# A change to a kernel

A Trainium2 kernel in Tile. Each change is traced through the code before it is run; then its result is given, and at the end why.

## The inputs

From the reference program:

~~~python
kernel_name = 'mk_decoder_postln_d1_seqx_r8_986c12'
~~~

The reference program's inputs, by name, type and shape:

~~~text
x: float32 [8, 128, 512]
ctx_4096: float32 [8, 128, 512]
mask_BxSxS2_ff0: float32 [8, 128, 128]
L0_attn_w_qkv: float32 [1536, 512]
L0_attn_b_qkv: float32 [1536]
L0_attn_w_out: float32 [512, 512]
L0_attn_b_out: float32 [512]
L0_xattn_wq: float32 [512, 4096]
L0_xattn_wk: float32 [512, 1024]
L0_xattn_wv: float32 [512, 1024]
L0_xattn_wo: float32 [4096, 512]
L0_ffn_gate_w: float32 [512, 8]
L0_ffn_up_w: float32 [512, 1024]
L0_ffn_down_w: float32 [1024, 512]
L0_ffn_fc1_w: float32 [512, 256]
L0_ffn_fc2_w: float32 [256, 512]
L0_ffn_expert_w: float32 [256, 256]
L0_ffn_ln_gamma: float32 [512]
L0_ffn_ln_beta: float32 [512]
~~~

## The kernel

This version passes the check below.

~~~python
from contextlib import ExitStack
import numpy as np
import concourse.bass as bass
import concourse.tile as tile
from concourse import mybir
from concourse._compat import with_exitstack
F32 = mybir.dt.float32
F32R = mybir.dt.float32r
BF16 = mybir.dt.bfloat16
AF = mybir.ActivationFunctionType
ALU = mybir.AluOpType
PSUM = bass.MemoryType.PSUM
DRAM = bass.MemoryType.DRAM
P = 128
B, S, D = 8, 128, 512
NT = B * S
KC = D // P
NH, HD = 32, 16
NG, GH = 8, 4
EPS = 1e-5
def bc(ap, axis, n):
    v = ap.unsqueeze(axis)
    shape = list(v.shape)
    shape[axis] = n
    return v.broadcast_to(shape)
@with_exitstack
def decoder_layer(ctx: ExitStack, tc: tile.TileContext, a, out):
    nc = tc.nc
    const = ctx.enter_context(tc.tile_pool(name="const", bufs=1))
    stage = ctx.enter_context(tc.tile_pool(name="stage", bufs=4))
    act = ctx.enter_context(tc.tile_pool(name="act", bufs=4))
    tok = ctx.enter_context(tc.tile_pool(name="tok", bufs=9))
    small = ctx.enter_context(tc.tile_pool(name="small", bufs=4))
    dram = ctx.enter_context(tc.tile_pool(name="scratch", bufs=1, space=DRAM))
    ps = ctx.enter_context(tc.tile_pool(name="ps", bufs=1, space=PSUM))
    nc.scalar.preload_act_table_set("natural_log_exp_and_others")
    eps = const.tile([P, 1], F32, name="eps")
    nc.vector.memset(eps, EPS)
    def col(name, src, n):
        t = const.tile([P, n], F32, name=name)
        nc.sync.dma_start(out=t, in_=src)
        return t
    def row(pool, name, src):
        t = pool.tile([P, D], F32, name=name)
        nc.sync.dma_start(out=t, in_=src.partition_broadcast(P))
        return t
    def f(t):
        return t.bitcast(F32)
    def split(src, hi, lo, lo_eng=None):
        nc.scalar.copy(hi, src)
        (lo_eng or nc.vector).tensor_tensor(lo, src, f(hi), ALU.subtract)
    def load_split(src, hi, lo, lo_eng=None, shape=None):
        shape = list(shape or src.shape)
        r = stage.tile([P, 512], F32, tag="raw", name="raw")
        n = 1
        for s in shape[1:]:
            n *= s
        v = r[:, :n]
        if len(shape) == 3:
            v = v.rearrange("p (a b) -> p a b", a=shape[1])
        nc.sync.dma_start(out=v, in_=src)
        split(v, hi, lo, lo_eng or nc.gpsimd)
    def mm3(po, pairs):
        n = len(pairs)
        for i, ((wh, wl), (xh, xl)) in enumerate(pairs):
            nc.tensor.matmul(po, wh, xh, start=i == 0, stop=False)
            nc.tensor.matmul(po, wh, xl, start=False, stop=False)
            nc.tensor.matmul(po, wl, xh, start=False, stop=i == n - 1)
    def psum(tag, bufs, n=512):
        return ps.tile([P, n], F32, tag=tag, bufs=bufs, name=f"ps_{tag}")
    def feature_major(src, pool, tag, bufs, halves, hf):
        hi = pool.tile([P, KC, 512], F32R, tag=tag, bufs=bufs, name="xT_h")
        lo = pool.tile([P, KC, 512], F32R, tag=tag, bufs=bufs, name="xT_l")
        for kc in range(KC):
            load_split(
                src[kc * P : (kc + 1) * P, hf * 512 : (hf + 1) * 512],
                hi[:, kc, :],
                lo[:, kc, :],
                nc.vector,
            )
        halves.append((hi, lo))
    def rstd_of(mv, name):
        v = mv[:, 1:2]
        r = small.tile([P, 1], F32, tag="rs0", name=f"{name}_r0")
        nc.scalar.activation(r, v, AF.Ln, bias=eps)
        nc.scalar.activation(r, r, AF.Exp, scale=-0.5)
        ve = small.tile([P, 1], F32, tag="rs1", name=f"{name}_ve")
        nc.vector.tensor_scalar(ve, v, EPS, -0.5, ALU.add, ALU.mult)
        t = small.tile([P, 1], F32, tag="rs2", name=f"{name}_t")
        nc.vector.tensor_scalar(t, r, r, ve, ALU.mult, ALU.mult)
        o = small.tile([P, 1], F32, tag="rs3", name=f"{name}_r")
        nc.vector.tensor_scalar(o, t, 1.5, r, ALU.add, ALU.mult)
        return o
    def moments(src, name):
        st = small.tile([P, 6], F32, tag="bst", name=f"{name}_st")
        nc.vector.bn_stats(st, src)
        mv = small.tile([P, 2], F32, tag="bmv", name=f"{name}_mv")
        nc.vector.bn_aggr(mv, st)
        return mv[:, 0:1], rstd_of(mv, name)
    def layernorm(dst, src, name):
        mean, r = moments(src, name)
        nc.vector.tensor_scalar(dst, src, mean, r, ALU.subtract, ALU.mult)
    def transpose4(src, tag, bufs):
        pt = psum(tag, bufs)
        for c in range(4):
            nc.tensor.transpose(pt[:, c * P : (c + 1) * P], src[:, c * P : (c + 1) * P], ident)
        return pt.rearrange("p (c n) -> p c n", c=4)
    def transpose_split(src, hi, lo, tag, bufs):
        split(transpose4(src, tag, bufs), hi, lo)
    zero = const.tile([P, 256], BF16, name="zero")
    nc.vector.memset(zero, 0.0)
    pz = psum("w", 1)
    for _ in range(14):
        nc.tensor.matmul(pz[:, 0:256], zero[:, 0:P], zero, start=True, stop=True)
    kscr = dram.tile([NG, 2, P, 512], F32, name="kscr")
    vscr = dram.tile([B, S, NG * P], F32, name="vscr")
    qscr = dram.tile([4, 2, 2, P, 512], F32, name="qscr")
    sscr = dram.tile([4, 2, 2, P, 512], F32, name="sscr")
    def rope(sw, pq, cos, sin, dst):
        nc.scalar.copy(sw[0:64, :], pq[64:128, :])
        nc.scalar.copy(sw[64:128, :], pq[0:64, :])
        v = lambda x: x.rearrange("p (b n) -> p b n", b=4)
        nc.vector.tensor_tensor(v(dst), v(pq), bc(cos, 1, 4), ALU.mult)
        nc.gpsimd.tensor_tensor(v(sw), v(sw), bc(sin, 1, 4), ALU.mult)
        nc.vector.tensor_tensor(dst, dst, sw, ALU.add)
    saw = tc.alloc_tile_pool(name="saw", bufs=1, side="right")
    ce = tc.alloc_tile_pool(name="ce", bufs=1)
    with tc.tile_pool(name="kv", bufs=1) as kv:
        cT, WK, WV = [], [], []
        def load_wk(g):
            wh = kv.tile([P, KC, P], F32R, tag="wk", bufs=16, name="wk_h")
            wl = kv.tile([P, KC, P], F32R, tag="wk", bufs=16, name="wk_l")
            load_split(a["wk"][:, g * P : (g + 1) * P].rearrange("(kc p) n -> p kc n", p=P), wh, wl, nc.vector)
            WK.append((wh, wl))
        def load_wv(c):
            wh = kv.tile([P, KC, 512], F32R, tag="wv", bufs=4, name="wv_h")
            wl = kv.tile([P, KC, 512], F32R, tag="wv", bufs=4, name="wv_l")
            for kc in range(KC):
                load_split(a["wv"][kc * P : (kc + 1) * P, c * 512 : (c + 1) * 512],
                           wh[:, kc, :], wl[:, kc, :], nc.vector)
            WV.append((wh, wl))
        def k_unit(hf, g):
            wh, wl = WK[g]
            pk = psum("a", 2)
            mm3(pk, [((wh[:, kc, :], wl[:, kc, :]), (cT[hf][0][:, kc, :], cT[hf][1][:, kc, :])) for kc in range(KC)])
            t = kv.tile([P, 512], F32, tag="rope_t", bufs=2, name="rope_t")
            rope(kv.tile([P, 512], F32, tag="rope_s", bufs=2, name="rope_s"), pk, cos_k, sin_k, t)
            nc.sync.dma_start(out=kscr[g, hf], in_=t)
        def v_unit(b, c):
            wh, wl = WV[c]
            xh, xl = cT[b // 4]
            sl = slice((b % 4) * P, (b % 4 + 1) * P)
            pv = psum("a", 2)
            mm3(pv, [((xh[:, kc, sl], xl[:, kc, sl]), (wh[:, kc, :], wl[:, kc, :])) for kc in range(KC)])
            vs = kv.tile([P, 512], F32, tag="vs", bufs=3, name="vs")
            nc.scalar.copy(vs, pv)
            nc.sync.dma_start(out=vscr[b, :, c * 512 : (c + 1) * 512], in_=vs)
        load_wk(0)
        feature_major(a["ctxT"], kv, "ctx", 4, cT, 0)
        load_wk(1)
        cos_k = col("cos_k", a["c_cos_k"], S)
        sin_k = col("sin_k", a["c_sin_k"], S)
        load_wv(0)
        for g in range(2, 5):
            load_wk(g)
        load_wv(1)
        for g in range(5, NG):
            load_wk(g)
        feature_major(a["ctxT"], kv, "ctx", 4, cT, 1)
        k_unit(0, 0)
        for g in range(1, NG):
            k_unit(0, g)
            v_unit((g - 1) % 4, (g - 1) // 4)
        k_unit(1, 0)
        v_unit(3, 1)
        for g in range(1, NG):
            k_unit(1, g)
            v_unit(4 + (g - 1) % 4, (g - 1) // 4)
        v_unit(7, 1)
    cos_q = col("cos_q", a["c_cos_q"], S)
    sin_q = col("sin_q", a["c_sin_q"], S)
    ident = col("ident", a["c_ident"], P)
    x1T = []
    x1 = []
    sd = tc.alloc_tile_pool(name="sd", bufs=1, side="right", reuse_waits="tile")
    sa = tc.alloc_tile_pool(name="sa", bufs=1, reuse_waits="tile")
    xT = []
    wv_h = saw.tile([P, KC, 512], F32R, tag="wbig", bufs=2, name="wv_h")
    wv_l = saw.tile([P, KC, 512], F32R, tag="wbig", bufs=2, name="wv_l")
    for kc in range(KC):
        load_split(a["wqkvT"][kc * P : (kc + 1) * P, 2 * D : 3 * D], wv_h[:, kc, :], wv_l[:, kc, :])
    feature_major(a["xT"], act, "act", 4, xT, 0)
    feature_major(a["xT"], act, "act", 4, xT, 1)
    bq = col("bqk", a["b_qkv"][0 : 2 * D].rearrange("(t p) -> p t", p=P), 8)
    bv = row(saw, "bv", a["b_qkv"][2 * D : 3 * D])
    bo = row(sd, "bo", a["b_out"])
    W = {}
    def load_wqk(t):
        W[t] = []
        for j in range(2):
            wh = saw.tile([P, KC, P], F32R, tag="wqk", bufs=4, name="wqk_h")
            wl = saw.tile([P, KC, P], F32R, tag="wqk", bufs=4, name="wqk_l")
            c0 = j * D + t * P
            load_split(a["wqkvT"][:, c0 : c0 + P].rearrange("(kc p) n -> p kc n", p=P), wh, wl)
            W[t].append((wh, wl))
    load_wqk(0)
    NK = 2
    kS = []
    for i in range(NK):
        t = sa.tile([96, 16, 2 * S], F32R, name=f"kS{i}")
        nc.gpsimd.memset(f(t), 0.0)
        kS.append(t)
    def qk_unit(t, hf, j):
        wh, wl = W[t][j]
        pq = psum("a", 2)
        mm3(pq, [((wh[:, kc, :], wl[:, kc, :]), (xT[hf][0][:, kc, :], xT[hf][1][:, kc, :])) for kc in range(KC)])
        h = sa.tile([P, 512], F32R, tag="qk", bufs=4, name="qk_h")
        l = sa.tile([P, 512], F32R, tag="qk", bufs=4, name="qk_l")
        bcol = bq[:, j * 4 + t : j * 4 + t + 1]
        nc.scalar.activation(h, pq, AF.Identity, bias=bcol)
        nc.vector.scalar_tensor_tensor(l, pq, bcol, f(h), ALU.add, ALU.subtract)
        for z, x in enumerate((h, l)):
            nc.sync.dma_start(out=(sscr if j else qscr)[t, hf, z], in_=f(x))
    for j in range(2):
        qk_unit(0, 0, j)
    VW = 32
    V = sa.tile([P, B, NH * 18 + VW - 18], F32, name="V")
    nc.gpsimd.memset(V, 1.0)
    for b in range(B):
        xh, xl = xT[b // 4]
        sl = slice((b % 4) * P, (b % 4 + 1) * P)
        pv = psum("a", 2)
        mm3(pv, [((xh[:, kc, sl], xl[:, kc, sl]), (wv_h[:, kc, :], wv_l[:, kc, :])) for kc in range(KC)])
        v3 = lambda x: x.rearrange("p (h d) -> p h d", h=NH)
        nc.vector.tensor_tensor(v3(V[:, b, 0 : NH * 18])[:, :, 0:16], v3(pv), v3(bv), ALU.add)
    for j in range(2):
        qk_unit(0, 1, j)
    O = [tok.tile([P, D], F32, tag="tok", name="O") for _ in range(B)]
    units = [(t, b) for t in range(4) for b in range(B)]
    AL, QS, KS, PR, PT, OT, OS = {}, {}, {}, {}, {}, {}, {}
    AO = psum("o", 1)
    def load_stack(k):
        t, hf = k // 2, k % 2
        if hf == 0:
            AL[t] = sa.tile([P, 8, S], F32, tag="alibi", bufs=2, name="alibi")
            nc.sync.dma_start(out=AL[t], in_=a["c_alibi"][:, t * 8 : (t + 1) * 8, :])
        qs = sa.tile([96, 4, 512], F32R, tag="qs", bufs=2, name="qs")
        for blk, z in enumerate((0, 0, 1)):
            nc.sync.dma_start(
                out=f(qs)[blk * 32 : blk * 32 + 32],
                in_=qscr[t, hf, z].rearrange("(r j) n -> r j n", j=4))
        QS[t, hf] = qs
        ks = kS[k % NK]
        for blk, z in enumerate((0, 1, 0)):
            for s in range(2):
                p0 = blk * 32 + s * 16
                nc.sync.dma_start(
                    out=f(ks)[p0 : p0 + 16, :, s * S : (s + 1) * S],
                    in_=sscr[t, hf, z, s * 64 : s * 64 + 64].rearrange("(d j) (b n) -> d (j b) n", j=4, b=4))
        KS[t, hf] = ks
    def sA(n):
        t, b = units[n]
        qs, ks, al = QS[t, b // 4], KS[t, b // 4], AL[t]
        nm = small.tile([P, 8], F32, tag="nm", name="nm")
        ns = sa.tile([P, 8, S], F32, tag="ns", bufs=2, name="ns")
        for jj in range(2):
            pS = psum("s", 2)
            for j in range(2):
                nc.tensor.matmul(
                    pS[:, j * 256 : j * 256 + 256], qs[:, jj * 2 + j, (b % 4) * S : (b % 4 + 1) * S],
                    ks[:, (jj * 2 + j) * 4 + b % 4, :], start=True, stop=True)
            for h4 in range(4):
                h = jj * 4 + h4
                nc.vector.tensor_tensor_reduce(
                    ns[:, h, :], pS[:, h4 * S : (h4 + 1) * S], al[:, h, :],
                    -0.25, 3.0e38, ALU.add, ALU.min, nm[:, h : h + 1])
            hs = slice(jj * 4, jj * 4 + 4)
            nc.gpsimd.tensor_tensor(ns[:, hs, :], ns[:, hs, :], bc(nm[:, hs], 2, S), ALU.subtract)
            nc.scalar.activation(ns[:, hs, :], ns[:, hs, :], AF.Exp, scale=-1.0)
        PR[n] = ns
    def sB(n):
        pT = sa.tile([P, 8, S], F32, tag="pT", bufs=2, name="pT")
        for j in range(2):
            sl = slice(j * 4, j * 4 + 4)
            nc.scalar.copy(pT[:, sl, :], transpose4(PR[n][:, sl, :].rearrange("p h n -> p (h n)"), "t", 2))
        PT[n] = pT
    def sC(n):
        t, b = units[n]
        pO = AO[:, 0:256]
        for z in range(2):
            for j in range(4):
                h = z * 4 + j
                c0 = (t * 8 + h) * 18
                nc.tensor.matmul(pO[32 * j : 32 * j + 32, z * S : z * S + S], V[:, b, c0 : c0 + VW], PT[n][:, h, :],
                                 start=True, stop=True)
        oS = sa.tile([P, 256], F32, tag="oS", bufs=2, name="oS")
        nc.scalar.copy(oS, pO)
        OS[n] = oS
    def sE(n):
        t, b = units[n]
        pT = AO[:, 256:512]
        for z in range(2):
            nc.tensor.transpose(pT[:, z * S : z * S + S], OS[n][:, z * S : z * S + S], ident)
        o3 = pT.rearrange("p (h d) -> p h d", d=32)
        rc = small.tile([P, 8], F32, tag="rc", name="rc")
        nc.vector.reciprocal(rc, o3[:, :, 16])
        nc.vector.tensor_tensor(
            O[b][:, t * P : (t + 1) * P].rearrange("p (h d) -> p h d", d=16), o3[:, :, 0:16], bc(rc, 2, 16), ALU.mult)
    WOUT = []
    def load_wout():
        wh = saw.tile([P, KC, 512], F32R, tag="wbig", bufs=2, name="wout_h")
        wl = saw.tile([P, KC, 512], F32R, tag="wbig", bufs=2, name="wout_l")
        for kc in range(KC):
            load_split(a["woutT"][kc * P : (kc + 1) * P, :], wh[:, kc, :], wl[:, kc, :])
        WOUT.extend((wh, wl))
    RES = {}
    def sD0(b):
        res = sd.tile([P, D], F32, tag="res", bufs=2, name="res")
        nc.sync.dma_start(out=res, in_=a["x"][b])
        nc.gpsimd.tensor_tensor(res, res, bo, ALU.add)
        RES[b] = res
    def sD1(b):
        if b % 4 == 0:
            x1T.append((act.tile([P, KC, 512], F32R, tag="act", bufs=4, name="x1T_h"),
                        act.tile([P, KC, 512], F32R, tag="act", bufs=4, name="x1T_l")))
        oh = sd.tile([P, KC, P], F32R, tag="oth", bufs=1, name="oT_h")
        ol = sd.tile([P, KC, P], F32R, tag="otl", bufs=1, name="oT_l")
        transpose_split(O[b], oh, ol, "w", 1)
        OT[b] = oh, ol
    def sD2(b):
        oh, ol = OT[b]
        wh, wl = WOUT
        res = RES[b]
        po = psum("a", 2)
        mm3(po, [((oh[:, kc, :], ol[:, kc, :]), (wh[:, kc, :], wl[:, kc, :])) for kc in range(KC)])
        nc.vector.tensor_tensor(res, po, res, ALU.add)
        xb = tok.tile([P, D], F32, tag="tok", name="x1")
        layernorm(xb, res, "ln1")
        x1.append(xb)
    def sD3(b):
        sl = slice((b % 4) * P, (b % 4 + 1) * P)
        transpose_split(x1[b], x1T[b // 4][0][:, :, sl], x1T[b // 4][1][:, :, sl], "w", 1)
    NU = len(units)
    for k in range(NK):
        load_stack(k)
    def drain(n):
        if 0 <= n - 30 < B:
            sD3(n - 30)
        if 0 <= n - 28 < B:
            sD2(n - 28)
        if 0 <= n - 27 < B:
            sD1(n - 27)
        if 0 <= n - 26 < B:
            sD0(n - 26)
    NUC = NG * B
    POOLS = {"ce": ce}
    KINDS = {
        "wq0": ("ce", 4), "wq1": ("ca", 4), "k": ("ca", 3), "v": ("ca", 6), "ns": ("ca", 3), "pt": ("ca", 4),
        "ot": ("ca", 4), "rope_s": ("ca", 2), "q": ("ca", 10), "wo0": ("ca", 8), "fy": ("ca", 4), "fz": ("ca", 2),
        "wo1": ("cb", 8), "fx": ("cb", 10),
    }
    def ct(kind, name, shape=(P, 512), dtype=F32R):
        pool, n = KINDS[kind]
        return POOLS[pool].tile(list(shape), dtype, tag=kind, bufs=n, name=name)
    WQ = {}
    flip = [0]
    def lo_engine():
        flip[0] += 1
        return nc.vector if flip[0] % 2 and flip[0] < 24 else nc.gpsimd
    def load_wq(g, h):
        kind = "wq0" if h < 2 else "wq1"
        wh, wl = ct(kind, "wq_h", (P, KC, P)), ct(kind, "wq_l", (P, KC, P))
        c0 = (g * GH + h) * P
        load_split(a["wq"][:, c0 : c0 + P].rearrange("(kc p) n -> p kc n", p=P), wh, wl, lo_engine())
        WQ[g, h] = wh, wl
    for n in range(-1, NU + 2):
        if 0 <= n < NU:
            sB(n)
        if n + 1 < NU:
            sA(n + 1)
            t, b = units[n + 1]
            if b == 0 and t < 3:
                load_wqk(t + 1)
            if b == 0 and t == 2:
                load_wout()
            k = t * 2 + b // 4 + NK
            if b % 4 == 3 and k < 8:
                load_stack(k)
        if 0 <= n - 1 < NU:
            sC(n - 1)
        if 0 <= n - 2 < NU:
            sE(n - 2)
        if 0 <= n < NU:
            t, b = units[n]
            if t < 3 and b < 4:
                qk_unit(t + 1, b // 2, b % 2)
        drain(n)
        if n in (20, 22):
            load_wq(0, (n - 20) // 2)
    sa.release()
    ca = tc.alloc_tile_pool(name="ca", bufs=1, reuse_waits="tile")
    POOLS["ca"] = ca
    WO, Q, KV = {}, {}, {}
    CP, CT, CO = {}, {}, {}
    def load_wo(g, h):
        kind = f"wo{g % 2}"
        wh, wl = ct(kind, "wo_h"), ct(kind, "wo_l")
        r0 = (g * GH + h) * P
        load_split(a["wo"][r0 : r0 + P, :], wh, wl, lo_engine())
        WO[g, h] = wh, wl
    def load_kv(u):
        g, hf = u // 2, u % 2
        k = ct("k", "k", (P, 512), F32)
        nc.sync.dma_start(out=k, in_=kscr[g, hf])
        vh = ct("v", "v_h", (P, 4, P), F32R)
        vl = ct("v", "v_l", (P, 4, P), F32R)
        load_split(vscr[hf * 4 : hf * 4 + 4, :, g * P : (g + 1) * P].rearrange("b k n -> k b n"), vh, vl)
        KV[u] = k, vh, vl
    def loads(k):
        if not 0 <= k < NUC:
            return
        u, h = k // 4, k % 4
        if u % 2 == 0:
            load_wq(u // 2, h)
            load_wo(u // 2, h)
        if h == 0:
            load_kv(u)
    def q_unit(k):
        if not 0 <= k < NUC:
            return
        u, h = k // 4, k % 4
        g, hf = u // 2, u % 2
        wh, wl = WQ[g, h]
        pq = psum("a", 2)
        mm3(pq, [((wh[:, kc, :], wl[:, kc, :]), (x1T[hf][0][:, kc, :], x1T[hf][1][:, kc, :])) for kc in range(KC)])
        Q[u, h] = ct("q", "q", dtype=F32)
        rope(ct("rope_s", "rope_s", dtype=F32), pq, cos_q, sin_q, Q[u, h])
    def cA(n):
        if not 0 <= n < NUC:
            return
        u, i = n // 4, n % 4
        b = (u % 2) * 4 + i
        k = KV[u][0]
        sl = slice(i * S, (i + 1) * S)
        mask = ca.tile([P, S], F32, tag="mask", bufs=2, name="mask")
        nc.sync.dma_start(out=mask, in_=a["mask"][b])
        nm = small.tile([P, GH], F32, tag="cnm", name="cnm")
        sm = small.tile([P, GH], F32, tag="csm", name="csm")
        ns = ct("ns", "ns", (P, GH, S), F32)
        pS = psum("s", 2)
        for h in range(GH):
            o = pS[:, h * S : (h + 1) * S]
            nc.tensor.matmul(o, Q[u, h][:, sl], k[:, sl], start=True, stop=True)
            nc.vector.tensor_tensor_reduce(
                ns[:, h, :], o, mask, -1.0, 3.0e38, ALU.add, ALU.min, nm[:, h : h + 1])
        for h in range(GH):
            nc.scalar.activation(ns[:, h, :], ns[:, h, :], AF.Exp, bias=nm[:, h : h + 1], scale=-1.0,
                                 accum_out=sm[:, h : h + 1])
        rc = small.tile([P, GH], F32, tag="crc", name="crc")
        nc.vector.reciprocal(rc, sm)
        nc.vector.tensor_tensor(ns, ns, bc(rc, 2, S), ALU.mult)
        CP[n] = ns
    def cB(n):
        if not 0 <= n < NUC:
            return
        pth = ct("pt", "pt_h", (P, GH, S), F32R)
        ptl = ct("pt", "pt_l", (P, GH, S), F32R)
        transpose_split(CP[n].rearrange("p h n -> p (h n)"), pth, ptl, "t", 2)
        CT[n] = pth, ptl
    def cC(n):
        if not 0 <= n < NUC:
            return
        u, i = n // 4, n % 4
        _, vh, vl = KV[u]
        pth, ptl = CT[n]
        pO = psum("o", 1)
        fl = lambda x: x.rearrange("p h n -> p (h n)")
        mm3(pO, [((vh[:, i, :], vl[:, i, :]), (fl(pth), fl(ptl)))])
        oh = ct("ot", "ot_h", (P, GH, S), F32R)
        ol = ct("ot", "ot_l", (P, GH, S), F32R)
        split(pO, fl(oh), fl(ol))
        CO[n] = oh, ol
    def cD(n):
        if not 0 <= n < NUC:
            return
        u, i = n // 4, n % 4
        b = (u % 2) * 4 + i
        oh, ol = CO[n]
        pw = psum("w", 1)
        mm3(pw, [((oh[:, h, :], ol[:, h, :]), WO[u // 2, h]) for h in range(GH)])
        nc.vector.tensor_tensor(x1[b], pw, x1[b], ALU.add)
    LA, LW = 6, 9
    def pair(kind, name, src, shape=(P, 512)):
        h, l = ct(kind, f"{name}_h", shape), ct(kind, f"{name}_l", shape)
        load_split(src, h, l)
        return h, l
    cols = lambda x, m: x[:, m * P : (m + 1) * P].rearrange("(kc p) n -> p kc n", p=P)
    F1, UP, DN, EF, EX, F2, AFF = [], [], [], [], [], [], []
    def ef_unit():
        eh, el = EX[0]
        for m in range(2):
            pe = psum("a", 2)
            sl = slice(m * P, (m + 1) * P)
            mm3(pe, [((eh[:, kc, sl], el[:, kc, sl]), F2[kc]) for kc in range(2)])
            h, l = ct("fx", "ef_h"), ct("fx", "ef_l")
            split(pe, h, l)
            EF.append((h, l))
    def up_load(m):
        UP.append(pair(("wq0", "wq1", "q", "q")[m // 2], "up", cols(a["up"], m), (P, KC, P)))
    def dn_load(k):
        DN.append(pair(f"wo{k // 4}", "dn", a["down"][k * P : (k + 1) * P, :]))
    def f1_load(m):
        rows = slice(m * 256, (m + 1) * 256)
        fh, fl = ct("fx", "f1_h", (P, 2, 272)), ct("fx", "f1_l", (P, 2, 256))
        load_split(a["fc1"][rows, :].rearrange("(kc p) n -> p kc n", p=P), fh[:, :, 0:256], fl)
        load_split(a["gate"][rows, :].rearrange("(kc p) n -> p kc n", p=P), fh[:, :, 256:264], fh[:, :, 264:272])
        F1.append((fh, fl))
    jobs = {
        42: [lambda: EX.append(pair("fx", "ex", a["expT"].rearrange("(kc p) n -> p kc n", p=P), (P, 2, 256)))],
        43: [lambda: F2.append(pair("fx", "f2", a["fc2"][0:P, :]))],
        44: [lambda: F2.append(pair("fx", "f2", a["fc2"][P : 2 * P, :]))],
        45: [ef_unit],
        47: [lambda: f1_load(0)],
        48: [lambda: f1_load(1)],
    }
    for m in range(4):
        jobs[51 + m] = [lambda m=m: up_load(m)]
        jobs[59 + m] = [lambda m=m: up_load(4 + m), lambda m=m: dn_load(m)]
    x2T = []
    def ln2(b):
        layernorm(x1[b], x1[b], "ln2")
        if b % 4 == 0:
            x2T.append((act.tile([P, KC, 512], F32R, tag="act", bufs=4, name="x2T_h"),
                        act.tile([P, KC, 512], F32R, tag="act", bufs=4, name="x2T_l")))
        sl = slice((b % 4) * P, (b % 4 + 1) * P)
        transpose_split(x1[b], x2T[b // 4][0][:, :, sl], x2T[b // 4][1][:, :, sl], "t", 2)
    load_wq(0, 2)
    load_kv(0)
    load_wq(0, 3)
    for n in range(NU + 2, NU + 7):
        drain(n)
        if n < NU + 6:
            q_unit(n - NU - 2)
    for h in range(2):
        load_wo(0, h)
    sd.release()
    saw.release()
    POOLS["cb"] = tc.alloc_tile_pool(name="cb", bufs=1, reuse_waits="tile")
    for h in range(2, 4):
        load_wo(0, h)
    for k in range(4, LW - 2):
        loads(k)
    for n in range(-2, NUC + 2):
        loads(n + LW)
        cA(n + 1)
        cB(n)
        cD(n - 1)
        cC(n)
        q_unit(n + LA)
        for job in jobs.get(n, []):
            job()
        if n - 2 >= NUC - 8:
            ln2(n - 2 - (NUC - 8))
    for k in range(4, 8):
        dn_load(k)
    gam = ct("fx", "gam", dtype=F32)
    nc.sync.dma_start(out=gam, in_=a["gamma"].partition_broadcast(P))
    bet = ct("fx", "bet", dtype=F32)
    nc.sync.dma_start(out=bet, in_=a["beta"].partition_broadcast(P))
    htags = ["v"] * 6 + ["pt"] * 4 + ["ot"] * 4 + ["k"] * 2
    def up_unit(hf, m):
        xh, xl = x2T[hf]
        wh, wl = UP[m]
        pu = psum("a", 2)
        mm3(pu, [((wh[:, kc, :], wl[:, kc, :]), (xh[:, kc, :], xl[:, kc, :])) for kc in range(KC)])
        r = ct("ns", "relu", (P, 512), F32)
        nc.scalar.activation(r, pu, AF.Relu)
        nc.gpsimd.tensor_tensor(r, r, r, ALU.mult)
        th, tl = htags[2 * m], htags[2 * m + 1]
        hh, hl = ct(th, "h_h"), ct(tl, "h_l")
        split(r, hh, hl)
        return hh, hl
    def lat_unit(hf, i, L):
        xh, xl = x2T[hf]
        sl = slice(i * P, (i + 1) * P)
        pl = psum("o", 1)
        for kc in range(KC):
            fh, fl = F1[kc // 2]
            j = kc % 2
            nc.tensor.matmul(pl[:, 0:272], xh[:, kc, sl], fh[:, j, :], start=kc == 0, stop=False)
            nc.tensor.matmul(pl[:, 0:264], xl[:, kc, sl], fh[:, j, 0:264], start=False, stop=False)
            nc.tensor.matmul(pl[:, 0:256], xh[:, kc, sl], fl[:, j, :], start=False, stop=kc == KC - 1)
        lg = small.tile([P, 8], F32, tag="lg", name="lg")
        nc.scalar.copy(lg, pl[:, 264:272])
        nc.vector.tensor_tensor(lg, pl[:, 256:264], lg, ALU.add)
        top = small.tile([P, 8], F32, tag="top", name="top")
        nc.vector.max(top, lg)
        rs = small.tile([P, 1], F32, tag="rsum", name="rsum")
        nc.vector.tensor_tensor(rs, top[:, 0:1], top[:, 1:2], ALU.add)
        lt = ct("fz", "lat", (P, 256), F32)
        nc.scalar.activation(lt, pl[:, 0:256], AF.Copy, scale=rs)
        pt = psum("t", 2)
        for kc in range(2):
            nc.tensor.transpose(pt[:, kc * P : (kc + 1) * P], lt[:, kc * P : (kc + 1) * P], ident)
        for kc in range(2):
            split(pt[:, kc * P : (kc + 1) * P], L[kc][0][:, sl], L[kc][1][:, sl])
    def out_unit(hf, i, H, L):
        b = hf * 4 + i
        sl = slice(i * P, (i + 1) * P)
        nc.gpsimd.tensor_tensor(x1[b], x1[b], bet, ALU.add)
        pd = psum("s", 2)
        mm3(pd, [((h[:, sl], l[:, sl]), w) for (h, l), w in zip(L + H, EF + DN)])
        mean, r = moments(pd, "ln3")
        z = ct("q", "z", dtype=F32)
        nc.vector.scalar_tensor_tensor(z, pd, mean, gam, ALU.subtract, ALU.mult)
        nc.vector.scalar_tensor_tensor(z, z, r, x1[b], ALU.mult, ALU.add)
        y = ct("rope_s", "y", (P, 512), F32)
        layernorm(y, z, "ln4")
        nc.sync.dma_start(out=out[b], in_=y)
    for hf in range(2):
        L = [(ct("fy", "lat_h"), ct("fy", "lat_l")) for _ in range(2)]
        for i in range(4):
            lat_unit(hf, i, L)
        H = [up_unit(hf, m) for m in range(8)]
        for i in range(4):
            out_unit(hf, i, H, L)
    for pool in (POOLS["cb"], ca, ce):
        pool.release()
def _consts():
    c = {}
    c["c_ident"] = np.eye(P, dtype=np.float32)
    inv = (np.float32(1.0) / np.float32(10000.0) ** (np.arange(0, P, 2, dtype=np.float32) / np.float32(P))).astype(np.float32)
    ang = np.arange(S, dtype=np.float32)[:, None] * inv[None, :]
    cos = np.concatenate([np.cos(ang), np.cos(ang)], -1).T.astype(np.float32)
    sin = np.concatenate([-np.sin(ang), np.sin(ang)], -1).T.astype(np.float32)
    sc = np.float32(1.0 / np.sqrt(np.float64(P)))
    c["c_cos_k"] = np.ascontiguousarray(cos)
    c["c_sin_k"] = np.ascontiguousarray(sin)
    c["c_cos_q"] = np.ascontiguousarray(cos * sc)
    c["c_sin_q"] = np.ascontiguousarray(sin * sc)
    m = np.arange(1, NH + 1, dtype=np.float32) * np.float32(8.0 / NH)
    slopes = (1.0 / np.power(2.0, m.astype(np.float64))).astype(np.float32)
    pos = np.arange(1 - S, 1, dtype=np.float32)
    al = (slopes[:, None] * pos[None, :]).astype(np.float32) * np.float32(4.0)
    causal = np.arange(S)[:, None] >= np.arange(S)[None, :]
    c["c_alibi"] = np.ascontiguousarray(
        np.where(causal[:, None, :], al[None, :, :], np.float32(-4.0e9)).astype(np.float32))
    return c
def kernel(x, ctx_4096, mask_BxSxS2_ff0, L0_attn_w_qkv, L0_attn_b_qkv, L0_attn_w_out, L0_attn_b_out,
           L0_xattn_wq, L0_xattn_wk, L0_xattn_wv, L0_xattn_wo, L0_ffn_gate_w, L0_ffn_up_w, L0_ffn_down_w,
           L0_ffn_fc1_w, L0_ffn_fc2_w, L0_ffn_expert_w, L0_ffn_ln_gamma, L0_ffn_ln_beta):
    import concourse.bacc as _bacc
    from concourse.bass_utils import run_bass_kernel_spmd as _run
    t = lambda v: np.ascontiguousarray(np.asarray(v).T)
    n = lambda v: np.ascontiguousarray(np.asarray(v))
    head = lambda r: r.reshape(4, 4, 2, HD).transpose(0, 2, 3, 1).reshape(-1)
    rows = np.arange(3 * D)
    order = np.concatenate([head(rows[:D]), head(rows[D : 2 * D]), rows[2 * D :]])
    arrays = {
        "x": n(x),
        "xT": t(np.asarray(x).reshape(NT, D)),
        "ctxT": t(np.asarray(ctx_4096).reshape(NT, D)),
        "mask": n(mask_BxSxS2_ff0),
        "wqkvT": t(np.asarray(L0_attn_w_qkv)[order]),
        "b_qkv": n(np.asarray(L0_attn_b_qkv)[order]),
        "woutT": t(L0_attn_w_out),
        "b_out": n(L0_attn_b_out),
        "wq": n(L0_xattn_wq),
        "wk": n(L0_xattn_wk),
        "wv": n(L0_xattn_wv),
        "wo": n(L0_xattn_wo),
        "gate": n(L0_ffn_gate_w),
        "up": n(L0_ffn_up_w),
        "down": n(L0_ffn_down_w),
        "fc1": n(L0_ffn_fc1_w),
        "fc2": n(L0_ffn_fc2_w),
        "expT": t(L0_ffn_expert_w),
        "gamma": n(L0_ffn_ln_gamma),
        "beta": n(L0_ffn_ln_beta),
    }
    arrays.update(_consts())
    nc = _bacc.Bacc("TRN2", target_bir_lowering=False, num_devices=1)
    feed, args = {}, {}
    for name, v in arrays.items():
        feed[f"in_{name}"] = v
        args[name] = nc.dram_tensor(f"in_{name}", v.shape, mybir.dt.from_np(v.dtype), kind="ExternalInput").ap()
    o = nc.dram_tensor("out_0", (B, S, D), F32, kind="ExternalOutput").ap()
    with tile.TileContext(nc, schedule_with_timeline_sim=True) as tc:
        decoder_layer(tc, args, o)
    r = _run(nc, [feed], core_ids=[0])
    return r.results[0]["out_0"]
~~~

## The check

Each version is built for the chip and then run in the instruction-level simulator with its race detector on. The run must end, and the outputs must be finite and agree with the reference within bounds. A version can fail by a data race, a semaphore race, a deadlock, NaN or inf, wrong values, a read of memory that it has not written, or a refusal by the build. The simulator fills memory that was never written with NaN and refuses most reads of bytes that still belong to an earlier tile. Tile gives a tile its slot at its first write; tiles of one tag take their slots in the order in which the code first writes them, while other ready work may be reordered; a deadlock over slots is found when the kernel is built. The race detector takes semaphore waits and drains, with what follows from them, as order. Queue order serves between TensorE's matmuls and transposes, except in the row-tile case below; on another engine it does not order a compute instruction's write after an earlier compute instruction's read, whatever the distance. It also counts as data races, when nothing orders them, two engines on one PSUM bank and 32-partition quadrant, reads included; two matmuls from different row tiles of one tiling mode into one bank and quadrant; and two Pool instructions in which different Q7 cores both read or both write the same 16 partitions, the cores being counted from each operand's start partition. A wait on an engine's compute instruction covers its earlier compute instructions. Most reads of SBUF or PSUM bytes last written under another tensor's name are refused, padding included.

## Change 1, to the kernel above

~~~diff
--- before.py
+++ after.py
@@ -226,7 +226,7 @@
     VW = 32
     V = sa.tile([P, B, NH * 18 + VW - 18], F32, name="V")
     nc.gpsimd.memset(V, 1.0)
-    for b in range(B):
+    def vs_unit(b):
         xh, xl = xT[b // 4]
         sl = slice((b % 4) * P, (b % 4 + 1) * P)
         pv = psum("a", 2)
@@ -235,15 +235,15 @@
         nc.vector.tensor_tensor(v3(V[:, b, 0 : NH * 18])[:, :, 0:16], v3(pv), v3(bv), ALU.add)
     for j in range(2):
         qk_unit(0, 1, j)
+    for b in range(4):
+        vs_unit(b)
     O = [tok.tile([P, D], F32, tag="tok", name="O") for _ in range(B)]
-    units = [(t, b) for t in range(4) for b in range(B)]
+    units = [(t, hf * 4 + i) for hf in range(2) for t in range(4) for i in range(4)]
     AL, QS, KS, PR, PT, OT, OS = {}, {}, {}, {}, {}, {}, {}
-    AO = psum("o", 1)
     def load_stack(k):
-        t, hf = k // 2, k % 2
-        if hf == 0:
-            AL[t] = sa.tile([P, 8, S], F32, tag="alibi", bufs=2, name="alibi")
-            nc.sync.dma_start(out=AL[t], in_=a["c_alibi"][:, t * 8 : (t + 1) * 8, :])
+        t, hf = k % 4, k // 4
+        AL[t, hf] = sa.tile([P, 8, S], F32, tag="alibi", bufs=2, name="alibi")
+        nc.sync.dma_start(out=AL[t, hf], in_=a["c_alibi"][:, t * 8 : (t + 1) * 8, :])
         qs = sa.tile([96, 4, 512], F32R, tag="qs", bufs=2, name="qs")
         for blk, z in enumerate((0, 0, 1)):
             nc.sync.dma_start(
@@ -260,7 +260,7 @@
         KS[t, hf] = ks
     def sA(n):
         t, b = units[n]
-        qs, ks, al = QS[t, b // 4], KS[t, b // 4], AL[t]
+        qs, ks, al = QS[t, b // 4], KS[t, b // 4], AL[t, b // 4]
         nm = small.tile([P, 8], F32, tag="nm", name="nm")
         ns = sa.tile([P, 8, S], F32, tag="ns", bufs=2, name="ns")
         for jj in range(2):
@@ -286,7 +286,7 @@
         PT[n] = pT
     def sC(n):
         t, b = units[n]
-        pO = AO[:, 0:256]
+        pO = psum("o", 1)[:, 0:256]
         for z in range(2):
             for j in range(4):
                 h = z * 4 + j
@@ -298,7 +298,7 @@
         OS[n] = oS
     def sE(n):
         t, b = units[n]
-        pT = AO[:, 256:512]
+        pT = psum("w", 1)[:, 0:256]
         for z in range(2):
             nc.tensor.transpose(pT[:, z * S : z * S + S], OS[n][:, z * S : z * S + S], ident)
         o3 = pT.rearrange("p (h d) -> p h d", d=32)
@@ -339,19 +339,13 @@
         x1.append(xb)
     def sD3(b):
         sl = slice((b % 4) * P, (b % 4 + 1) * P)
-        transpose_split(x1[b], x1T[b // 4][0][:, :, sl], x1T[b // 4][1][:, :, sl], "w", 1)
+        transpose_split(x1[b], x1T[b // 4][0][:, :, sl], x1T[b // 4][1][:, :, sl], "a", 2)
     NU = len(units)
-    for k in range(NK):
-        load_stack(k)
-    def drain(n):
-        if 0 <= n - 30 < B:
-            sD3(n - 30)
-        if 0 <= n - 28 < B:
-            sD2(n - 28)
-        if 0 <= n - 27 < B:
-            sD1(n - 27)
-        if 0 <= n - 26 < B:
-            sD0(n - 26)
+    load_stack(0)
+    def drain(n, d):
+        for lag, step in ((5, sD3), (3, sD2), (2, sD1), (0, sD0)):
+            if n - lag in d:
+                step(d[n - lag])
     NUC = NG * B
     POOLS = {"ce": ce}
     KINDS = {
@@ -373,28 +367,30 @@
         c0 = (g * GH + h) * P
         load_split(a["wq"][:, c0 : c0 + P].rearrange("(kc p) n -> p kc n", p=P), wh, wl, lo_engine())
         WQ[g, h] = wh, wl
+    D0 = {20 + 2 * b: b for b in range(4)}
     for n in range(-1, NU + 2):
         if 0 <= n < NU:
             sB(n)
         if n + 1 < NU:
             sA(n + 1)
-            t, b = units[n + 1]
-            if b == 0 and t < 3:
-                load_wqk(t + 1)
-            if b == 0 and t == 2:
+            m, i = (n + 1) // 4, (n + 1) % 4
+            if i == 0 and m < 3:
+                load_wqk(m + 1)
+            if n + 1 == 17:
                 load_wout()
-            k = t * 2 + b // 4 + NK
-            if b % 4 == 3 and k < 8:
-                load_stack(k)
         if 0 <= n - 1 < NU:
             sC(n - 1)
         if 0 <= n - 2 < NU:
             sE(n - 2)
         if 0 <= n < NU:
-            t, b = units[n]
-            if t < 3 and b < 4:
-                qk_unit(t + 1, b // 2, b % 2)
-        drain(n)
+            m, i = n // 4, n % 4
+            if m < 3:
+                qk_unit(m + 1, i // 2, i % 2)
+            if m == 3:
+                vs_unit(4 + i)
+            if i == 1 and m < 7:
+                load_stack(m + 1)
+        drain(n, D0)
         if n in (20, 22):
             load_wq(0, (n - 20) // 2)
     sa.release()
@@ -537,10 +533,11 @@
     load_wq(0, 2)
     load_kv(0)
     load_wq(0, 3)
-    for n in range(NU + 2, NU + 7):
-        drain(n)
-        if n < NU + 6:
-            q_unit(n - NU - 2)
+    D1 = {b: 4 + b for b in range(4)}
+    for n in range(8):
+        drain(n, D1)
+        if n < 4:
+            q_unit(n)
     for h in range(2):
         load_wo(0, h)
     sd.release()
~~~

### Trace

1. The diff, hunk by hunk.
 - The V loop becomes `vs_unit(b)`: tag "a" PSUM, tile `V`, and it reads `wv_h`, `wv_l`, `xT`, `bv`.
 - `vs_unit(0..3)` run after `qk_unit(0, 1, j)`. `units` is ordered half, t, i. `AO` is dropped. `load_stack` uses t = k % 4, hf = k // 4 and loads alibi on every call.
 - `sA` indexes `AL[t, b // 4]`.
 - `sC` takes a "o" bank per unit; `sE` takes a "w" bank per unit.
 - `sD3` moves from tag "w" to "a". One `load_stack(0)` remains before the loop. `drain(n, d)` uses lags 5, 3, 2, 0.
 - The unit loop places `load_wqk` by m = (n + 1) // 4, `load_wout` by n + 1 == 17, and `qk_unit`, `vs_unit`, `load_stack` by m = n // 4, with `D0` = {20:0, 22:1, 24:2, 26:3}.
 - The tail loop is `range(8)` with `D1` = {0:4, 1:5, 2:6, 3:7}.

2. V and its memory. The memset of `V` to 1.0 precedes every `vs_unit`, so columns 16 and 17 of each head stay 1.0. `vs_unit(4 + i)` runs at m == 3, n = 12..15. The first `sC` with b = 4 is unit 16, issued at n = 17. All of `V` is written before it is read.

3. Does `load_wout` take the "wbig" slots too early? It runs when `n + 1 == 17`, at n = 16. The last reader of `wv_h` is `vs_unit(7)` at n = 15. The two slots free in code order, and the first use of `WOUT` is `sD2(0)` at n = 23.

4. Scratch order for `load_stack(m + 1)` at n = 4m + 1. For m = 0 it reads `qscr[1, 0]` and `sscr[1, 0]`, written by `qk_unit(1, 0, 0)` at n = 0 and `qk_unit(1, 0, 1)` at n = 1, above it in the same iteration. For m = 3, k = 4 means t = 0, hf = 1, written before the loop. For m = 6, k = 7 means t = 3, hf = 1, written at n = 10 and 11. The consumer `sA` of unit 4(m + 1) is issued at n = 4m + 3, later than the load. `kS[k % 2]` was last read for k - 2 by unit 4m - 1, whose `sA` was issued at n = 4m - 2. The tracked accesses give the order.

5. "wqk" has four slots and each t takes four tiles (two j, hi and lo). `load_wqk(2)` comes at n = 3, when n + 1 = 4. `qk_unit(1, 1, 1)`, the last reader of `W[1][1]`, stands later in that same iteration. Could that deadlock? The j = 1 tiles of W[2] must wait for that unit, but the unit needs only W[1], `xT`, `bq`, an "a" bank, "qk" tiles and the scratch `sscr`. None of these depends on W[2], and other ready work may go ahead of an instruction that waits for a slot. The wait is satisfiable.

6. PSUM. The tags are a 2, s 2, t 2, w 1, o 1: eight banks, as before. In `sC` the bank is released after `nc.scalar.copy(oS, pO)`; in `sE` after the reciprocal and the multiply. `sD1` shares "w" with `sE`, but neither holds a bank while needing a later one of that tag. `pO` matmuls write all 128 partitions (4 × 32) and both column halves before the copy. No unwritten PSUM is read.

7. "tok", nine slots. `O[0..3]` are first written at n = 2..5 and `O[4..7]` at n = 18..21 by `sE`. `x1[0]` is first written at n = 23 and takes the ninth slot. `x1[1]` at n = 25 needs `O[0]`, last read by `sD1(0)` at n = 22. `O[0]` itself is complete after `sE(12)` at n = 14. This order holds.

8. "act", four slots. `x1T[0]` is first written by `sD3(0)` at n = 25; the last reads of `xT` are `qk_unit` at n = 11 and `vs_unit(7)` at n = 15. The pairs free up in time.

9. "res", two slots. In the main loop `sD0(2)` is at n = 24, after `sD2(0)` at n = 23. In the tail, `sD0(6)` at n = 2 stands before `sD2(4)` at n = 3, which releases the slot. `sD2(4)` needs `OT[4]` (from `sD1(4)` at n = 2), `WOUT` and `RES[4]`, none of them behind `RES[6]`. It delays only.

10. Are all drain steps reached? The main loop runs n = -1..33. For `D0`, `sD3` is at n = 25, 27, 29, 31, so b = 0..3 all finish. The tail runs `for n in range(8):`, n = 0..7. `sD0` is at n = 0..3, `sD1` at 2..5, `sD2` at 3..6. `sD3` fires when `n - 5` is in `D1`: n = 5 gives b = 4, n = 6 gives b = 5, n = 7 gives b = 6. b = 7 needs n = 8, which the loop never reaches.

11. Does another line supply `sD3(7)`? The only caller of `sD3` is `drain`, and the only calls of `drain` are these two loops. In the code before the change the tail ran n = 34..38 and `sD3(7)` came at n - 30 = 7, n = 37. So the new bound drops a call which the old one contained.

12. What reads the missing part? `sD3(7)` would write `x1T[1][0][:, :, 384:512]` and the same columns of `x1T[1][1]`. In the loop `for n in range(-2, NUC + 2)`, `q_unit(n + LA)` at n = -2 is k = 4: u = 1, hf = 1. Its matmuls take `x1T[hf][0][:, kc, :]` and `x1T[hf][1][:, kc, :]`, all 512 columns. Columns 384..511 of that tile were never written under its name. The slot belongs to the "act" tag and earlier held one of the `xT` tiles, whose bytes are still there. The read is therefore of another tile's data, on every schedule.

13. Remaining places. `x1` itself has eight entries, as `sD2(7)` runs at n = 6. `q_unit(0..3)` at tail n = 0..3 read `x1T[0]`, which is complete. The SBUF tile shapes and buffer counts do not grow. Nothing earlier in the stream fails.

14. Weighing. The slot waits of steps 5 and 9 are satisfiable, and no unordered access was found. The certain fault is the missing `sD3(7)`: the first matmul of `q_unit(4)` should be refused for reading bytes of `x1T[1]` that still belong to an `xT` tile. That refusal should come ahead of any NaN or wrong output.

Verdict before the run: it reads memory that it has not written, or goes out of bounds (chance of passing: 3 in 100).

### Result

The version read memory that it had not written, or went out of bounds.

~~~text
RuntimeError: Attempt to read data for sbuf tensor x1T_h_3365 (id: 443) accessed memory that's potentially conflicting with
  - xT_h_873 (line 72, id: 121)
~~~

## Trying a fix

Steps 10 to 12 found this fault. In the message, `x1T_h_3365` is `x1T[1][0]`, short of `sD3(7)`, and `xT_h_873`, made at line 72, is the earlier "act" tile. The tail must reach n = 8; `D0` already ends at n = 31.

~~~diff
--- before.py
+++ after.py
@@ -535,5 +535,5 @@
     load_wq(0, 3)
     D1 = {b: 4 + b for b in range(4)}
-    for n in range(8):
+    for n in range(9):
         drain(n, D1)
         if n < 4:
~~~

At n = 8 only `sD3(7)` fires, after `sD2(7)` at n = 6, so both tiles of `x1T[1]` are whole before `q_unit(4)`. It adds one bank of tag "a", which waits on nothing later, and no SBUF tile. The guard `n < 4` still gives four Q units. The remaining risk is a fault later in the run that the refused read hid, though the code there is unchanged. Chance of passing: 92 in 100.

The patched version passed the check.

The pass confirms that the added trip at n = 8 cures the fault: `sD3(7)` is now issued, and the refusal is gone. Nothing that the check detects stood behind it. The patch gives up no part of the change. No other printed loop shows the same slip. The patched version was not run on a chip.

## Why change 1 failed

The rule comes from the code and the stated check: most reads of SBUF or PSUM bytes are refused unless the bytes were last written under that tile's name. Where later code reads what the last stage writes and no other code makes the calls left over, a loop that drains a staged schedule must therefore run to its largest key plus its largest lag, here 3 + 5 = 8. Before the change, the tail's last trip, n = 38, lay past the last transpose.

The result on a chip would be harmed (not run): the code leaves old `xT` values in those columns, so block 7's queries would be computed from them.

The trace in hindsight. The forecast before the first run was right, and steps 10 to 12 decided it. Recounted and agreeing: old `sD3(7)` at n = 37, `sD2(7)` at n = 6, the last `sD3` of `D0` at 26 + 5 = 31, and k = 4 at n = -2. Because the program was built and ran, the slot doubts of steps 3, 5, 7, 8 and 9 ended without a build deadlock. The refused run left open whether the parts after the read are correct; the patched version ran through them and agreed with the reference within bounds.

To carry over. When a staged drain is moved onto a new loop with keys and lags, add the largest key to the largest lag and check that the loop reaches that sum, or that other code makes the calls left over before their results are read. Then find the first reader of what the last stage writes.
